# A change to a kernel

A Trainium2 kernel in raw Bass. Each change is traced through the code before it is run; then its result is given, and at the end why.

## The inputs

The reference program's inputs, by name, type and shape:

~~~text
x: float32 [32, 112, 256]
ctx_1024: float32 [32, 375, 256]
L0_attn_norm_w: float32 [256]
L0_attn_norm_b: float32 [256]
L0_attn_qkv_w: float32 [768, 256]
L0_attn_qkv_b: float32 [768]
L0_attn_proj_w: float32 [256, 256]
L0_attn_proj_b: float32 [256]
L0_xattn_w_cq: float32 [256]
L0_xattn_b_cq: float32 []
L0_xattn_w_c: float32 [256]
L0_xattn_b_c: float32 []
L0_xattn_w_q: float32 [256]
L0_xattn_b_q: float32 []
L0_xattn_W_l: float32 [256, 1024]
L0_xattn_b_l: float32 [256]
L0_ffn_gate_w: float32 [8, 256]
L0_ffn_correction_bias: float32 [8]
L0_ffn_Wg: float32 [8, 256, 128]
L0_ffn_Wu: float32 [8, 256, 128]
L0_ffn_Wd: float32 [8, 128, 256]
L0_ffn_Wg_s: float32 [256, 128]
L0_ffn_Wu_s: float32 [256, 128]
L0_ffn_Wd_s: float32 [128, 256]
~~~

## The kernel

This version passes the check below. Parts that the changes do not touch are left out, as marked.

~~~python
from contextlib import ExitStack
import numpy as np
import concourse.bass as bass
from concourse import mybir
F32 = mybir.dt.float32
F32R = mybir.dt.float32r
ALU = mybir.AluOpType
ACT = mybir.ActivationFunctionType
AX = mybir.AxisListType.X
P = 128
STREAMS = 4
LN_EPS = 1e-5
# ... lines 13 to 17 left out
def is_first(g):
    return isinstance(g, int) and g == 0
def f32(ap):
    return ap.bitcast(F32)
def decoder_layer(nc, x, ctx, ctx_t, norm_w, norm_b, qkv_wt, qk_b, v_b, proj_wt, proj_b, w_cq, b_cq, w_c, b_c,
                  w_q, b_q, wl_t, b_l, gate_t, corr, wg, wu, wd, wg_s, wu_s, wd_s, ident_in, tri8_in,
                  tri4_in, diag_in, out):
    B, L, D = x.shape
    S = ctx.shape[1]
    KB = D // P
    I = wg.shape[2]
    G = STREAMS
# ... lines 30 to 33 left out
    TOK = G * L
# ... lines 35 to 43 left out
        pe.matmul(dst, a_lo, b_hi, start=first, stop=False, **kw)
        pe.matmul(dst, a_hi, b_lo, start=False, stop=False, **kw)
        return pe.matmul(dst, a_hi, b_hi, start=False, stop=last, **kw)
    outer = ExitStack()
    with outer:
        bank = [outer.enter_context(nc.psum_tensor(f"bank{n}", [P, 512], F32)) for n in range(8)]
        ident = outer.enter_context(nc.sbuf_tensor("ident", [P, P], F32))
        held = outer.enter_context(nc.sbuf_tensor("held", [P, 1 + STREAMS], F32))
        x2_st = outer.enter_context(nc.semaphore("x2_stored"))
        def osb(name, shape, dt=F32):
            return outer.enter_context(nc.sbuf_tensor(name, shape, dt))
        def osem(name):
            return outer.enter_context(nc.semaphore(name))
# ... lines 57 to 129 left out
        def copy_logits(act, g):
            act.wait_ge(lg_mm, g + 1)
            act.activation(lgt[:, :], h_bank[0][0:2 * NEXP, :], ACT.Copy).then_inc(lgt_ok, 1)
        with ExitStack() as c1:
            def sb(name, shape, dt=F32):
                return c1.enter_context(nc.sbuf_tensor(name, shape, dt))
            def sem(name):
                return c1.enter_context(nc.semaphore(name))
# ... lines 138 to 143 stand in the diff
            wqkv_f = ctxf[:, 2:4, :, :].rearrange("p g b d -> p (g b d)").rearrange("p (k n) -> p k n", k=KB)
            wl_f = tmp_all[:, :, :].rearrange("p g (k n) -> p (g k) n", n=D)
            wqkv_hi, wqkv_lo = sb("wqkv_hi", [P, KB, 3 * D], F32R), sb("wqkv_lo", [P, KB, 3 * D], F32R)
            wp_hi, wp_lo = sb("wp_hi", [P, KB, D], F32R), sb("wp_lo", [P, KB, D], F32R)
            wl_hi, wl_lo = sb("wl_hi", [P, 4 * KB, D], F32R), sb("wl_lo", [P, 4 * KB, D], F32R)
# ... lines 149 to 154 stand in the diff
            b3, b_sum = sb("b3", [L, 3]), sb("b_sum", [L, 1])
            diag = sb("diag", [L, G, G])
            mhalf, eps, one, mone, pheld = (sb(n, [L, G]) for n in ("mhalf", "eps", "one", "mone", "pheld"))
            xt = sb("xt", [L, G, D])
            st1, mv1 = sb("st1", [L, G, 6]), sb("mv1", [L, G, 2])
            ln1 = sb("ln1", [L, 10, G])
            hh, res = h3[0:L, :, :], x2n[0:L, :, :]
            h_hi, h_lo = h3_hi0[:, :, 0:TOK], h3_lo0[:, :, 0:TOK]
            v_hi, v_lo = (v[:, :].rearrange("p (k t) -> p k t", k=KB) for v in (shared_hi, shared_lo))
            op_hi = [sb(f"op_hi{j}", [P, 512], F32R) for j in range(G)]
            op_lo = [sb(f"op_lo{j}", [P, 512], F32R) for j in range(G)]
            tmp = [tmp_all[:, j, :] for j in range(G)]
            smx, ssum, sinv = sb("smx", [P, G, 2]), sb("ssum", [P, G, 2]), sb("sinv", [P, G, 2])
# ... lines 168 to 170 left out
            cwc, rdot = sb("cwc", [L, D]), sb("rdot", [L, G])
# ... lines 172 to 179 left out
            smx2, ssum2, sinv2 = sb("smx2", [L, G]), sb("ssum2", [L, G]), sb("sinv2", [L, G])
            m4 = sb("m4", [L, G])
# ... lines 182 to 188 left out
            x4 = ctw
            x4_hi, x4_lo = cw_hi, cw_lo
            w_in, wpl_in, late_in, x_in = sem("qkv_weights_in"), sem("proj_and_l_weights_in"), sem("constants_in"), sem("x_in")
# ... lines 192 to 195 left out
            bias_mm, bias_ok = sem("bias_product"), sem("bias_ready")
            consts = sem("constants_set")
# ... lines 198 to 204 stand in the diff
            g_mm, g_hi_ok, g_lo_ok = sem("probs_proj_product"), sem("probs_proj_hi"), sem("probs_proj_lo")
            ao_mm, x1_ok, st2_ok, mv2_ok = sem("attention_out"), sem("x1_ready"), sem("ln2_stats"), sem("ln2_moments")
            r2a_ok, r2_ok, c_ok, x1b_ok = sem("ln2_var_eps"), sem("ln2_rstd"), sem("c_ready"), sem("x1_biased")
            rdot_ok = sem("row_term_ready")
# ... lines 209 to 211 left out
            s_mm, smx2_ok, exp2_ok, sinv2_ok = sem("similarity"), sem("sim_max"), sem("sim_exp"), sem("sim_inv_sum")
            m4_ok = sem("row_max_ready")
            t_a, a_hi_ok, a_lo_ok = sem("a_transposed"), sem("a_hi_ready"), sem("a_lo_ready")
            c2q_mm, c2q_ok, x3_ok = sem("c2q_product"), sem("c2q_copied"), sem("c_c2q_ready")
            t_x, x_hi_ok, x_lo_ok = sem("x23_transposed"), sem("x23_hi_ready"), sem("x23_lo_ready")
            t_m, mneg_ok, mexp_ok, minv_ok, mrow_ok = sem("m_transposed"), sem("m_max"), sem("m_exp"), sem("m_inv_sum"), sem("b_att_rows")
            t_b, b4_ok, bm_ok, q2c_mm, q2cr_ok = sem("b_att_transposed"), sem("b_att_columns"), sem("b_att_masked"), sem("q2c_product"), sem("q2c_rows")
            t_q, q2c_ok, x4_ok, x4_hi_ok, x4_lo_ok = sem("q2c_transposed"), sem("q2c_ready"), sem("x4_ready"), sem("x4_hi_ready"), sem("x4_lo_ready")
# ... lines 220 to 226 left out
            LN1_STEPS = 10
            block = c1.enter_context(nc.Block())
            @block.sync
            def _(sp):
# ... lines 231 to 283 left out
                for half, w in enumerate((wg_s, wu_s)):
                    sp.dma_start(gate_up_weights(shared_f)[:, half, :, :], w.rearrange("(k p) n -> p k n", p=P)).then_inc(shared_in, 16)
                sp.dma_start(shared_f[:, GU:GU + D], wd_s).then_inc(shared_in, 16)
                sp.wait_ge(x1_ok, G * NGRP)
                sp.wait_ge(x2_st, 16 * (NGRP - 1))
                load_norm(sp, 0)
# ... lines 290 to 302 stand in the diff
                for half in range(KB):
                    for k in range(KB):
                        last = pe.matmul(v_bank[1][:, half:half + 1], wqkv_f[:, k, 2 * D + half * P:2 * D + (half + 1) * P],
# ... lines 306 to 309 left out
                def z_q2c(g, q):
                    if q == 0:
                        pe.wait_ge(x4_lo_ok, g + 1)
                    for j in (2 * q, 2 * q + 1):
                        for k in range(KB):
                            last = mm3(pe, z_of(j), x4_hi[:, j, k, :], x4_lo[:, j, k, :], wl_hi[:, 3 * KB + k, :],
                                       wl_lo[:, 3 * KB + k, :], False, k == KB - 1, skip_group_check=True)
                    last.then_inc(z_mm, 1)
                def group(i, last_group):
# ... lines 319 to 328 stand in the diff
                        for half in range(KB):
                            q = slice(half * P, (half + 1) * P)
                            last = mm3(pe, bank[j][:, half * D:(half + 1) * D], op_hi[j][0:L, q], op_lo[j][0:L, q],
                                       op_hi[j][0:L, D:2 * D], op_lo[j][0:L, D:2 * D], True, True)
                        last.then_inc(sc_mm, 1)
                    def v_product(half):
                        pe.wait_ge(h_lo_ok, ev[G - 1])
                        n = slice(2 * D + half * P, 2 * D + (half + 1) * P)
# ... lines 337 to 350 left out
                    def attention_out(j):
                        if j == 0:
                            pe.wait_ge(v_lo_ok, KB * (i + 1))
                        pe.wait_ge(g_lo_ok, ev[j])
                        t = slice(j * L, (j + 1) * L)
                        for k in range(KB):
                            n = slice(k * D, (k + 1) * D)
                            last = mm3(pe, bank[j][0:L, 0:D], v_hi[:, k, t], v_lo[:, k, t], op_hi[j][:, n], op_lo[j][:, n],
                                       k == 0, k == KB - 1)
                        last.then_inc(ao_mm, 1)
# ... lines 361 to 372 left out
                    def similarity(j):
# ... lines 374 to 379 left out
                        last.then_inc(s_mm, 1)
                    qk_product(0)
                    qk_product(1)
                    qk_product(2)
                    qk_product(3)
                    scores(0)
# ... lines 386 to 404 stand in the diff
                    turn_c(3)
# ... lines 406 to 418 left out
                    pe.wait_ge(m4_ok, G * (i + 1))
                    pe.transpose(m_bank[0:G, 0:L], m4[:, :], ident[0:L, 0:L]).then_inc(t_m, 1)
                    for j in range(G):
                        pe.wait_ge(a_lo_ok, ev[j])
                        for b in range(NSB):
                            t = slice(b * L, (b + 1) * L)
# ... lines 425 to 430 stand in the diff
                        pe.wait_ge(x3_ok, ev[j])
                        for k in range(2 * KB):
                            last = pe.transpose(bank[j][:, k * L:(k + 1) * L], tmp[j][0:L, k * P:(k + 1) * P], ident[0:L, 0:L])
                        last.then_inc(t_x, 1)
                        if j == 0:
                            pe.transpose(m_bank[0:L, P:P + G], mrow[:, :], ident[0:G, 0:G]).then_inc(t_b, 1)
# ... lines 437 to 445 left out
                    def z_c2q(j):
# ... lines 447 to 449 left out
                        for k in range(2 * KB):
                            t = slice(k * L, (k + 1) * L)
                            mm3(pe, z_of(j), op_hi[j][:, t], op_lo[j][:, t], wl_hi[:, KB + k, :], wl_lo[:, KB + k, :], False, False,
                                skip_group_check=True)
                            if j == 0 and k == 0:
                                for h in range(KB):
                                    last = pe.transpose(m_bank[:, h * G:(h + 1) * G], q2c_row[:, h * P:(h + 1) * P], ident[0:G, 0:G])
# ... lines 457 to 466 stand in the diff
                        z_q2c(i, 0)
                        z_q2c(i, 1)
                    if last_group:
# ... lines 470 to 475 stand in the diff
                    group(i, False)
                group(NGRP - 1, True)
            @block.scalar
            def _(act):
                def residual(g):
                    act.wait_ge(x_in, 16 * (g + 1))
                    act.wait_ge(ln1_step, LN1_STEPS * (g + 1))
                    if not is_first(g):
                        act.wait_ge(x1_ok, G * g)
                    for j in range(G):
                        act.activation(res[:, j, :], xt[:, j, :], ACT.Identity, bias=ln1[:, 9, j:j + 1],
                                       scale=ln1[:, 7, j:j + 1]).then_inc(res0_ok, 1)
                def context_hi(i, j):
                    act.wait_ge(cx_in[j], 32 * (i + 1))
                    act.activation(ctxt_hi[:, j, :, 0:S], ctxtf[:, j, :, :], ACT.Copy)
                    act.activation(ctx_hi[:, j, :, :], ctxf[0:SB, j, :, :], ACT.Copy).then_inc(cx_hi_ok, 1)
# ... lines 492 to 519 stand in the diff
                        act.activation(v_hi[:, half, :], v_bank[half][:, 0:TOK], ACT.Identity,
                                       bias=v_bias[:, half:half + 1]).then_inc(v_hi_ok, 1)
                    def probs_proj_high(j):
                        act.wait_ge(g_mm, ev[j])
                        act.activation(op_hi[j][:, :], bank[j][:, :], ACT.Copy).then_inc(g_hi_ok, 1)
                    def c_high(j):
                        act.wait_ge(t_c, ev[j])
                        tc = bank[j][:, 0:KB * L].rearrange("p (k t) -> p k t", k=KB)
                        act.activation(ct[:, j, :, :], tc, ACT.Copy).then_inc(ct_ok, 1)
                        act.activation(c_hi[:, j, :, :], tc, ACT.Copy).then_inc(c_hi_ok, 1)
# ... lines 530 to 561 stand in the diff
                    for j in range(G):
                        act.wait_ge(smx2_ok, ev[j])
                        act.activation(tmp[j][0:L, 0:S], bank[j][0:L, 0:S], ACT.Exp, bias=smx2[:, j:j + 1],
                                       accum_out=ssum2[:, j:j + 1]).then_inc(exp2_ok, 1)
                    for j in range(G):
                        act.wait_ge(t_a, ev[j])
                        act.activation(op_hi[j][0:SB, 0:NSB * L], bank[j][0:SB, 0:NSB * L], ACT.Copy).then_inc(a_hi_ok, 1)
                    act.wait_ge(mneg_ok, i + 1)
                    act.activation(mexp[:, :], m_bank[0:G, 0:L], ACT.Exp, bias=mneg[:, :], accum_out=msum[:, :]).then_inc(mexp_ok, 1)
                    for j in range(G):
# ... lines 572 to 582 stand in the diff
                    if last:
                        x4_high(i)
# ... lines 585 to 605 stand in the diff
                group(NGRP - 1, True)
            @block.gpsimd
            def _(pool):
                def ln1_scalars(g):
                    pool.wait_ge(mv1_ok, G * (g + 1))
                    if not is_first(g):
# ... lines 612 to 631 left out
                def residual_bias(g):
                    for j in range(G):
                        pool.wait_ge(res0_ok, G * g + j + 1)
                        pool.tensor_tensor(res[:, j, :], res[:, j, :], pb_wide[:, :], ALU.add).then_inc(res_ok, 1)
                def context_lo(i, j):
# ... lines 637 to 649 stand in the diff
                        pool.tensor_tensor(r2a[:, j:j + 1], mv2[:, j, 1:2], eps[:, j:j + 1], ALU.add).then_inc(r2a_ok, 1)
                        pool.wait_ge(r2a_ok, ev[j])
                        pool.tensor_tensor(r2[:, j:j + 1], r2a[:, j:j + 1], mhalf[:, j:j + 1], ALU.pow).then_inc(r2_ok, 1)
                    def c_weighted(j):
                        pool.wait_ge(ct_ok, ev[j])
                        pool.tensor_tensor(pheld[:, j:j + 1], one[:, 0:1], one[:, 0:1], ALU.add)
# ... lines 656 to 666 left out
                    for j in range(G):
                        pool.wait_ge(c_ok, ev[j])
                        if j == 0:
                            pool.wait_ge(x2_st, 16 * (i + 1))
# ... lines 671 to 697 stand in the diff
                        dve.bn_aggr(mv1[:, j, :], st1[:, j, :]).then_inc(mv1_ok, 1)
                def normalise_h(g):
                    dve.wait_ge(ln1_step, LN1_STEPS * (g + 1))
                    if not is_first(g):
                        dve.wait_ge(t_h, G * g)
# ... lines 703 to 722 stand in the diff
                        dve.wait_ge(sc_mm, ev[j])
                        dve.reduce_max(smx[:, j, :], bank[j][:, :].rearrange("p (h k) -> p h k", h=KB), AX, negate=True).then_inc(smx_ok, 1)
                    def inv_sum(j):
                        dve.wait_ge(exp_ok, ev[j])
                        dve.reciprocal(sinv[:, j, :], ssum[:, j, :]).then_inc(sinv_ok, 1)
                    def probs_low(j):
# ... lines 729 to 735 stand in the diff
                        dve.wait_ge(ao_mm, ev[j])
                        dve.tensor_tensor(x1[:, j, :], bank[j][0:L, 0:D], res[:, j, :], ALU.add).then_inc(x1_ok, 1)
                    def x1_stats(j):
                        dve.wait_ge(x1_ok, ev[j])
                        dve.bn_stats(st2[:, j, :], x1[:, j, :]).then_inc(st2_ok, 1)
                    def x1_moments(j):
                        dve.wait_ge(st2_ok, ev[j])
                        dve.tensor_copy(held[0:L, 1 + j:2 + j], mhalf[:, 0:1])
                        dve.bn_aggr(mv2[:, j, :], st2[:, j, :]).then_inc(mv2_ok, 1)
                    def c_rows(j):
                        dve.wait_ge(r2_ok, ev[j])
                        dve.wait_ge(mv2_ok, ev[j])
                        dve.tensor_scalar(c[:, j, :], x1[:, j, :], mv2[:, j, 0:1], r2[:, j:j + 1], ALU.subtract, ALU.mult).then_inc(c_ok, 1)
                    def v_low(half):
                        dve.wait_ge(v_hi_ok, KB * i + half + 1)
                        dve.scalar_tensor_tensor(v_lo[:, half, :], v_bank[half][:, 0:TOK], v_bias[:, half:half + 1],
                                                 f32(v_hi[:, half, :]), ALU.add, ALU.subtract).then_inc(v_lo_ok, 1)
                    def probs_proj_low(j):
                        dve.wait_ge(g_hi_ok, ev[j])
                        dve.tensor_tensor(op_lo[j][:, :], bank[j][:, :], f32(op_hi[j][:, :]), ALU.subtract).then_inc(g_lo_ok, 1)
                    def c_low(j):
                        dve.wait_ge(c_hi_ok, ev[j])
                        dve.tensor_tensor(c_lo[:, j, :, :], bank[j][:, 0:KB * L].rearrange("p (k t) -> p k t", k=KB),
                                          f32(c_hi[:, j, :, :]), ALU.subtract).then_inc(c_lo_ok, 1)
# ... lines 760 to 836 stand in the diff
                            dve.reduce_max(mneg[:, :], m_bank[0:G, 0:L], AX, negate=True).then_inc(mneg_ok, 1)
# ... lines 838 to 843 stand in the diff
                    dve.tensor_scalar(mrow[:, :], mexp[:, :], minv[:, 0:1], None, ALU.mult).then_inc(mrow_ok, 1)
                    for j in range(G):
                        dve.wait_ge(c2q_ok, ev[j])
# ... lines 847 to 860 stand in the diff
                                          ALU.subtract).then_inc(x_lo_ok, 1)
# ... lines 862 to 880 stand in the diff
                        x2_sum(i, 0)
                        x2_sum(i, 1)
# ... lines 883 to 890 left out
                dve.memset(held[:, 0:1], 0.0).then_inc(x2_ok, PAIRS)
# ... lines 892 to 898 stand in the diff
                dve.tensor_scalar(nwq[:, :], nw[:, :], ATT_SCALE, None, ALU.mult).then_inc(nwq_ok, 1)
                dve.wait_ge(nwq_ok, 1)
                normalise_h(0)
                dve.wait_ge(w_split, QKV_SPLITS // 2)
                for k in range(KB):
                    for n, scale in qkv_parts:
                        dve.scalar_tensor_tensor(wqkv_lo[:, k, n], wqkv_f[:, k, n], scale[:, k:k + 1], f32(wqkv_hi[:, k, n]),
                                                 ALU.mult, ALU.subtract).then_inc(w_split, 1)
                dve.wait_ge(bias_mm, 1)
                dve.tensor_tensor(qk_bias[:, :], m_bank[0:L, :], qk_bias0[:, :], ALU.add).then_inc(qk_bias_ok, 1)
# ... lines 909 to 916 stand in the diff
                dve.wait_ge(late_in, 16 * LATE_LOADS)
                dve.reduce_sum(b_sum[:, :], b3[:, :], AX).then_inc(b_sum_ok, 1)
# ... lines 919 to 922 left out
                dve.tensor_tensor(gate[:, :, NEXP:2 * NEXP], gate_f[:, :, :], f32(gate[:, :, 0:NEXP]), ALU.subtract).then_inc(gate_ok, 1)
# ... lines 924 to 927 left out
        with ExitStack() as c2:
            def sb(name, shape, dt=F32):
                return c2.enter_context(nc.sbuf_tensor(name, shape, dt))
            def sem(name):
                return c2.enter_context(nc.semaphore(name))
# ... lines 933 to 1239 left out
def kernel(**inputs):
# ... lines 1241 to 1243 left out
    D = a["x"].shape[2]
# ... lines 1245 to 1266 left out
~~~

## The check

Each version is built for the chip and then run in the instruction-level simulator with its race detector on. The run must end, and the outputs must be finite and agree with the reference within bounds. A version can fail by a data race, a semaphore race, a deadlock, NaN or inf, wrong values, a read of memory that it has not written, or a refusal by the build. The simulator fills memory that was never written with NaN and refuses most reads of bytes that still belong to an earlier tile.

## Change 1, to the kernel above

~~~diff
--- before.py
+++ after.py
@@ -138,6 +138,7 @@
             v_bank = bank[6:8]
             z_bank = bank[4:6]
             m_bank = bank[6]
+            t_bank = bank[7]
             ctxf = sb("ctxf", [P, G, NSB, D])
             tmp_all = sb("tmp", [P, G, 512])
             assert 2 * NSB == 3 * KB
@@ -149,6 +150,8 @@
             nw, nb, nwq = sb("nw", [P, KB]), sb("nb", [P, KB]), sb("nwq", [P, KB])
             nb_wide = sb("nb_wide", [P, KB, L])
             qk_bias, qk_bias0 = sb("qk_bias", [L, 2 * D]), sb("qk_bias0", [L, 2 * D])
+            qk_rows, qk_row_hi = sb("qk_rows", [P, 2 * D], F32R), sb("qk_row_hi", [2, 2 * D], F32R)
+            two_ones = sb("two_ones", [P, L], F32R)
             v_bias, v_bias0 = sb("v_bias", [P, KB]), sb("v_bias0", [P, KB])
             pb_wide, bl_wide, wc_wide = sb("pb_wide", [L, D]), sb("bl_wide", [L, D]), sb("wc_wide", [L, D])
             wcq, wq = sb("wcq", [P, KB]), sb("wq", [P, KB])
@@ -198,7 +201,8 @@
             st1_ok, mv1_ok, ln1_step = sem("ln1_stats"), sem("ln1_moments"), sem("ln1_scalars")
             hh_ok, res0_ok, res_ok = sem("hh_ready"), sem("residual_scaled"), sem("residual_ready")
             t_h, h_hi_ok, h_lo_ok = sem("h_transposed"), sem("h_hi_ready"), sem("h_lo_ready")
-            qk_mm, qk_f_ok, qk_hi_ok, qk_lo_ok = sem("qk_product"), sem("qk_biased"), sem("qk_hi_ready"), sem("qk_lo_ready")
+            rows_set, rows_ok = sem("bias_rows_set"), sem("bias_rows_ready")
+            qk_mm, qk_hi_ok, qk_lo_ok = sem("qk_product"), sem("qk_hi_ready"), sem("qk_lo_ready")
             v_mm, v_hi_ok, v_lo_ok = sem("v_product"), sem("v_hi_ready"), sem("v_lo_ready")
             sc_mm, smx_ok, exp_ok, sinv_ok = sem("scores_product"), sem("scores_max"), sem("scores_exp"), sem("scores_inv_sum")
             w_hi_ok, w_lo_ok = sem("probs_hi_ready"), sem("probs_lo_ready")
@@ -290,13 +294,13 @@
                 group(NGRP - 1, True)
             @block.tensor
             def _(pe):
-                def turn_h(g):
-                    for j in range(G):
-                        pe.wait_ge(hh_ok, G * g + j + 1)
-                        for k in range(KB):
-                            t = pe.transpose(bank[j][:, k * L:(k + 1) * L], hh[:, j, k * P:(k + 1) * P], ident[0:L, 0:L])
-                        t.then_inc(t_h, 1)
-                turn_h(0)
+                def turn_h(g, j, dst):
+                    pe.wait_ge(hh_ok, G * g + j + 1)
+                    for k in range(KB):
+                        t = pe.transpose(dst[:, k * L:(k + 1) * L], hh[:, j, k * P:(k + 1) * P], ident[0:L, 0:L])
+                    t.then_inc(t_h, 1)
+                for j in range(G):
+                    turn_h(0, j, bank[j])
                 pe.wait_ge(wide, 1)
                 for k in range(KB):
                     pe.matmul(m_bank[0:L, :], nb_wide[:, k, :], wqkv_f[:, k, 0:2 * D], start=(k == 0), stop=(k == KB - 1))
@@ -319,10 +323,11 @@
                     ev = [G * i + j + 1 for j in range(G)]
                     def qk_product(j):
                         pe.wait_ge(h_lo_ok, ev[j])
+                        pe.matmul(bank[j][0:L, :], two_ones[:, :], qk_rows[:, :], start=True, stop=False)
                         for k in range(KB):
                             t = slice(j * L, (j + 1) * L)
                             last = mm3(pe, bank[j][0:L, :], h_hi[:, k, t], h_lo[:, k, t], wqkv_hi[:, k, 0:2 * D],
-                                       wqkv_lo[:, k, 0:2 * D], k == 0, k == KB - 1)
+                                       wqkv_lo[:, k, 0:2 * D], False, k == KB - 1)
                         last.then_inc(qk_mm, 1)
                     def scores(j):
                         pe.wait_ge(qk_lo_ok, ev[j])
@@ -386,19 +391,19 @@
                     scores(1)
                     scores(2)
                     scores(3)
+                    if not is_first(i):
+                        z_q2c(i - 1, 0)
+                        z_q2c(i - 1, 1)
                     v_product(0)
                     probs_proj(0)
                     v_product(1)
                     probs_proj(1)
                     probs_proj(2)
+                    attention_out(0)
                     probs_proj(3)
-                    attention_out(0)
                     attention_out(1)
                     attention_out(2)
                     attention_out(3)
-                    if not is_first(i):
-                        z_q2c(i - 1, 0)
-                        z_q2c(i - 1, 1)
                     turn_c(0)
                     turn_c(1)
                     turn_c(2)
@@ -425,6 +430,9 @@
                             last = mm3(pe, bank[j][0:L, 0:D], op_hi[j][0:SB, t], op_lo[j][0:SB, t], ctx_hi[:, j, b, :],
                                        ctx_lo[:, j, b, :], b == 0, b == NSB - 1)
                         last.then_inc(c2q_mm, 1)
+                    if not last_group:
+                        for j in range(2):
+                            turn_h(i + 1, j, t_bank[:, j * KB * L:(j + 1) * KB * L])
                     for j in range(2):
                         if j == 0:
                             pe.wait_ge(mrow_ok, i + 1)
@@ -457,10 +465,11 @@
                                 last.then_inc(t_q, 1)
                     z_c2q(0)
                     z_c2q(1)
+                    if not last_group:
+                        pe.wait_ge(h_lo_ok, G * (i + 1) + 2)
+                        for j in range(2, G):
+                            turn_h(i + 1, j, t_bank[:, (j - 2) * KB * L:(j - 1) * KB * L])
                     z_c2q(2)
-                    if not last_group:
-                        pe.wait_ge(x_lo_ok, ev[G - 1])
-                        turn_h(i + 1)
                     z_c2q(3)
                     if last_group:
                         turn_h3(pe, 0)
@@ -470,6 +479,7 @@
                         pe.wait_ge(gate_ok, 1)
                         logits(pe, 0, h3_hi0, h3_lo0)
                 pe.wait_ge(bias_ok, 2)
+                pe.wait_ge(rows_ok, 1)
                 pe.wait_ge(w_split, QKV_SPLITS)
                 group(0, False)
                 with pe.Fori(1, NGRP - 1) as i:
@@ -492,28 +502,27 @@
                 def x4_high(g):
                     act.wait_ge(x4_ok, g + 1)
                     act.activation(x4_hi[:, :, :, :], x4[:, :, :, :], ACT.Copy).then_inc(x4_hi_ok, 1)
-                def h_high(g):
-                    for j in range(G):
-                        act.wait_ge(t_h, G * g + j + 1)
-                        act.activation(h_hi[:, :, j * L:(j + 1) * L], bank[j][:, 0:KB * L].rearrange("p (k t) -> p k t", k=KB),
-                                       ACT.Copy).then_inc(h_hi_ok, 1)
+                def h_high(g, j, src):
+                    act.wait_ge(t_h, G * g + j + 1)
+                    act.activation(h_hi[:, :, j * L:(j + 1) * L], src.rearrange("p (k t) -> p k t", k=KB),
+                                   ACT.Copy).then_inc(h_hi_ok, 1)
                 def group(i, last):
                     ev = [G * i + j + 1 for j in range(G)]
                     def qk_high(j):
-                        act.wait_ge(qk_f_ok, ev[j])
-                        act.activation(op_hi[j][0:L, :], tmp[j][0:L, :], ACT.Copy).then_inc(qk_hi_ok, 1)
+                        act.wait_ge(qk_mm, ev[j])
+                        act.activation(op_hi[j][0:L, :], bank[j][0:L, :], ACT.Copy).then_inc(qk_hi_ok, 1)
                     def exps(j):
                         act.wait_ge(smx_ok, ev[j])
                         for half in range(KB):
                             n = slice(half * D, (half + 1) * D)
-                            e = act.activation(tmp[j][:, n], bank[j][:, n], ACT.Exp, bias=smx[:, j, half:half + 1],
+                            e = act.activation(bank[j][:, n], bank[j][:, n], ACT.Exp, bias=smx[:, j, half:half + 1],
                                                accum_out=ssum[:, j, half:half + 1])
                         e.then_inc(exp_ok, 1)
                     def probs_high(j):
                         act.wait_ge(sinv_ok, ev[j])
                         for half in range(KB):
                             n = slice(half * D, (half + 1) * D)
-                            w = act.activation(op_hi[j][:, n], tmp[j][:, n], ACT.Copy, scale=sinv[:, j, half:half + 1])
+                            w = act.activation(op_hi[j][:, n], bank[j][:, n], ACT.Copy, scale=sinv[:, j, half:half + 1])
                         w.then_inc(w_hi_ok, 1)
                     def v_high(half):
                         act.wait_ge(v_mm, KB * i + half + 1)
@@ -530,32 +539,31 @@
                     def c_weighted_high(j):
                         act.wait_ge(ctw_ok, ev[j])
                         act.activation(cw_hi[:, j, :, :], ctw[:, j, :, :], ACT.Copy).then_inc(cw_hi_ok, 1)
+                    qk_high(0)
+                    qk_high(1)
                     if not is_first(i):
                         x4_high(i - 1)
-                    qk_high(0)
-                    qk_high(1)
-                    context_hi(i, 3)
                     qk_high(2)
                     qk_high(3)
                     exps(0)
+                    exps(1)
                     probs_high(0)
-                    exps(1)
                     exps(2)
                     probs_high(1)
                     exps(3)
+                    v_high(0)
                     probs_high(2)
                     probs_high(3)
-                    v_high(0)
+                    probs_proj_high(0)
                     v_high(1)
-                    probs_proj_high(0)
                     probs_proj_high(1)
                     probs_proj_high(2)
                     probs_proj_high(3)
                     c_high(0)
                     c_high(1)
                     c_high(2)
+                    c_weighted_high(0)
                     c_high(3)
-                    c_weighted_high(0)
                     c_weighted_high(1)
                     c_weighted_high(2)
                     c_weighted_high(3)
@@ -572,11 +580,14 @@
                         act.wait_ge(c2q_mm, ev[j])
                         act.wait_ge(sinv2_ok, ev[j])
                         act.activation(tmp[j][0:L, 0:D], bank[j][0:L, 0:D], ACT.Copy, scale=sinv2[:, j:j + 1]).then_inc(c2q_ok, 1)
+                    if not last:
+                        for j in range(2):
+                            h_high(i + 1, j, t_bank[:, j * KB * L:(j + 1) * KB * L])
                     for j in range(G):
                         act.wait_ge(t_x, ev[j])
                         act.activation(op_hi[j][:, 0:2 * KB * L], bank[j][:, 0:2 * KB * L], ACT.Copy).then_inc(x_hi_ok, 1)
-                        if j % 2 and not last:
-                            context_hi(i + 1, j // 2)
+                        if j == 1 and not last:
+                            context_hi(i + 1, 0)
                         if j == 1 and last:
                             act.wait_ge(shared_in, 48)
                             act.activation(shared_hi[:, 0:GU + D], shared_f[:, :], ACT.Copy).then_inc(shared_hi_ok, 1)
@@ -585,21 +596,26 @@
                         h3_high(act, 0, h3_hi0)
                         copy_logits(act, 0)
                     else:
-                        h_high(i + 1)
+                        for j in range(2, G):
+                            h_high(i + 1, j, t_bank[:, (j - 2) * KB * L:(j - 1) * KB * L])
+                        residual(i + 1)
+                        context_hi(i + 1, 1)
                         context_hi(i + 1, 2)
-                        residual(i + 1)
+                        context_hi(i + 1, 3)
                 act.wait_ge(nwq_ok, 1)
                 for k in range(KB):
                     for n, scale in qkv_parts:
                         act.activation(wqkv_hi[:, k, n], wqkv_f[:, k, n], ACT.Copy, scale=scale[:, k:k + 1]).then_inc(w_split, 1)
+                for j in range(G):
+                    h_high(0, j, bank[j][:, 0:KB * L])
                 context_hi(0, 0)
-                h_high(0)
                 context_hi(0, 1)
                 residual(0)
                 act.wait_ge(wpl_in, 32)
                 act.activation(wp_hi[:, :, :], wp_f[:, :, :], ACT.Copy)
                 act.activation(wl_hi[:, :, :], wl_f[:, :, :], ACT.Copy).then_inc(w2_hi_ok, 1)
                 context_hi(0, 2)
+                context_hi(0, 3)
                 group(0, False)
                 with act.Fori(1, NGRP - 1) as i:
                     group(i, False)
@@ -637,13 +653,16 @@
                     pool.wait_ge(cx_hi_ok, G * i + j + 1)
                     pool.tensor_tensor(ctxt_lo[:, j, :, 0:S], ctxtf[:, j, :, :], f32(ctxt_hi[:, j, :, 0:S]), ALU.subtract)
                     pool.tensor_tensor(ctx_lo[:, j, :, :], ctxf[0:SB, j, :, :], f32(ctx_hi[:, j, :, :]), ALU.subtract).then_inc(cx_lo_ok, 1)
+                def x4_low(g):
+                    pool.wait_ge(x4_hi_ok, g + 1)
+                    pool.tensor_tensor(x4_lo[:, :, :, :], x4[:, :, :, :], f32(x4_hi[:, :, :, :]), ALU.subtract).then_inc(x4_lo_ok, 1)
                 def group(i, last):
                     ev = [G * i + j + 1 for j in range(G)]
-                    for j in range(G):
-                        pool.wait_ge(qk_hi_ok, ev[j])
-                        pool.tensor_tensor(op_lo[j][0:L, :], tmp[j][0:L, :], f32(op_hi[j][0:L, :]), ALU.subtract).then_inc(qk_lo_ok, 1)
+                    context_lo(i, 1)
+                    if not is_first(i):
+                        x4_low(i - 1)
+                    residual_bias(i)
                     context_lo(i, 2)
-                    residual_bias(i)
                     context_lo(i, 3)
                     def rstd2(j):
                         pool.wait_ge(mv2_ok, ev[j])
@@ -671,27 +690,28 @@
                         pool.tensor_tensor(x2b[:, j, :], x1[:, j, :], bl_wide[:, :], ALU.add).then_inc(x1b_ok, 1)
                     if not last:
                         ln1_scalars(i + 1)
+                        pool.wait_ge(x3_ok, ev[G - 1])
                         context_lo(i + 1, 0)
-                        context_lo(i + 1, 1)
                     else:
                         rstd3(pool, 0)
+                        x4_low(i)
                 pool.wait_ge(consts, 6)
                 ln1_scalars(0)
                 pool.wait_ge(late_in, 16 * LATE_LOADS)
                 context_lo(0, 0)
-                context_lo(0, 1)
                 group(0, False)
                 with pool.Fori(1, NGRP - 1) as i:
                     group(i, False)
                 group(NGRP - 1, True)
             @block.vector
             def _(dve):
+                def ln1_stats(g, j):
+                    if j == 0:
+                        dve.wait_ge(x_in, 16 * (g + 1))
+                        if not is_first(g):
+                            dve.wait_ge(ln1_step, LN1_STEPS * g)
+                    dve.bn_stats(st1[:, j, :], xt[:, j, :]).then_inc(st1_ok, 1)
                 def ln1_moments(g):
-                    dve.wait_ge(x_in, 16 * (g + 1))
-                    if not is_first(g):
-                        dve.wait_ge(ln1_step, LN1_STEPS * g)
-                    for j in range(G):
-                        dve.bn_stats(st1[:, j, :], xt[:, j, :]).then_inc(st1_ok, 1)
                     dve.wait_ge(st1_ok, G * (g + 1))
                     dve.tensor_copy(held[0:L, 0:1], mhalf[:, 0:1])
                     for j in range(G):
@@ -703,20 +723,16 @@
                     for j in range(G):
                         dve.tensor_scalar(hh[:, j, :], xt[:, j, :], mv1[:, j, 0:1], ln1[:, 6, j:j + 1], ALU.subtract,
                                           ALU.mult).then_inc(hh_ok, 1)
-                def x4_low(g):
-                    dve.wait_ge(x4_hi_ok, g + 1)
-                    dve.tensor_tensor(x4_lo[:, :, :, :], x4[:, :, :, :], f32(x4_hi[:, :, :, :]), ALU.subtract).then_inc(x4_lo_ok, 1)
                 def x2_sum(g, q):
                     dve.wait_ge(x1b_ok, G * (g + 1))
                     dve.wait_ge(z_mm, PAIRS * g + q + 1)
                     dve.tensor_tensor(x2b[:, 2 * q:2 * q + 2, :], z_bank[q][0:L, :].rearrange("p (g d) -> p g d", g=2),
                                       x2b[:, 2 * q:2 * q + 2, :], ALU.add).then_inc(x2_ok, 1)
-                def h_low(g):
-                    for j in range(G):
-                        dve.wait_ge(h_hi_ok, G * g + j + 1)
-                        t = slice(j * L, (j + 1) * L)
-                        dve.tensor_tensor(h_lo[:, :, t], bank[j][:, 0:KB * L].rearrange("p (k t) -> p k t", k=KB),
-                                          f32(h_hi[:, :, t]), ALU.subtract).then_inc(h_lo_ok, 1)
+                def h_low(g, j, src):
+                    dve.wait_ge(h_hi_ok, G * g + j + 1)
+                    t = slice(j * L, (j + 1) * L)
+                    dve.tensor_tensor(h_lo[:, :, t], src.rearrange("p (k t) -> p k t", k=KB),
+                                      f32(h_hi[:, :, t]), ALU.subtract).then_inc(h_lo_ok, 1)
                 def group(i, last):
                     ev = [G * i + j + 1 for j in range(G)]
                     def score_max(j):
@@ -729,7 +745,7 @@
                         dve.wait_ge(w_hi_ok, ev[j])
                         for half in range(KB):
                             n = slice(half * D, (half + 1) * D)
-                            w = dve.scalar_tensor_tensor(op_lo[j][:, n], tmp[j][:, n], sinv[:, j, half:half + 1], f32(op_hi[j][:, n]),
+                            w = dve.scalar_tensor_tensor(op_lo[j][:, n], bank[j][:, n], sinv[:, j, half:half + 1], f32(op_hi[j][:, n]),
                                                          ALU.mult, ALU.subtract)
                         w.then_inc(w_lo_ok, 1)
                     def x1_sum(j):
@@ -760,77 +776,90 @@
                     def c_weighted_low(j):
                         dve.wait_ge(cw_hi_ok, ev[j])
                         dve.tensor_tensor(cw_lo[:, j, :, :], ctw[:, j, :, :], f32(cw_hi[:, j, :, :]), ALU.subtract).then_inc(cw_lo_ok, 1)
-                    def qk_biased(j):
-                        dve.wait_ge(qk_mm, ev[j])
-                        dve.tensor_tensor(tmp[j][0:L, :], bank[j][0:L, :], qk_bias[:, :], ALU.add).then_inc(qk_f_ok, 1)
-                    qk_biased(0)
-                    qk_biased(1)
-                    qk_biased(2)
-                    qk_biased(3)
-                    score_max(0)
-                    if not is_first(i):
-                        x4_low(i - 1)
-                    inv_sum(0)
-                    score_max(1)
-                    score_max(2)
-                    probs_low(0)
-                    inv_sum(1)
-                    score_max(3)
-                    inv_sum(2)
-                    probs_low(1)
-                    inv_sum(3)
-                    probs_low(2)
-                    v_low(0)
-                    probs_low(3)
-                    v_low(1)
-                    probs_proj_low(0)
-                    probs_proj_low(1)
-                    probs_proj_low(2)
-                    probs_proj_low(3)
-                    dve.wait_ge(res_ok, G * (i + 1))
-                    x1_sum(0)
-                    x1_sum(1)
-                    x1_stats(0)
-                    x1_stats(1)
-                    x1_moments(0)
-                    x1_sum(2)
-                    x1_moments(1)
-                    x1_sum(3)
-                    x1_stats(2)
-                    c_rows(0)
-                    x1_moments(2)
-                    x1_stats(3)
-                    c_rows(1)
-                    x1_moments(3)
-                    c_low(0)
-                    c_rows(2)
-                    c_rows(3)
-                    if not is_first(i):
-                        x2_sum(i - 1, 0)
-                    c_low(1)
-                    c_low(2)
-                    c_low(3)
-                    c_weighted_low(0)
-                    c_weighted_low(1)
-                    c_weighted_low(2)
-                    if not is_first(i):
-                        x2_sum(i - 1, 1)
-                    c_weighted_low(3)
-                    for j in range(G):
-                        dve.wait_ge(s_mm, ev[j])
-                        dve.reduce_max(smx2[:, j:j + 1], bank[j][0:L, 0:S], AX, negate=True).then_inc(smx2_ok, 1)
+                    def qk_low(j):
+                        dve.wait_ge(qk_hi_ok, ev[j])
+                        dve.tensor_tensor(op_lo[j][0:L, :], bank[j][0:L, :], f32(op_hi[j][0:L, :]), ALU.subtract).then_inc(qk_lo_ok, 1)
+                    def row_term(j):
                         dve.wait_ge(c_ok, ev[j])
                         if j:
                             dve.wait_ge(rdot_ok, ev[j - 1])
                         dve.scalar_tensor_tensor(cwc[:, :], c[:, j, :], 1.0, wc_wide[:, :], ALU.mult, ALU.mult,
                                                  accum_out=rdot[:, j:j + 1]).then_inc(rdot_ok, 1)
-                    for j in range(G):
-                        dve.wait_ge(smx2_ok, ev[j])
-                        dve.wait_ge(rdot_ok, ev[j])
-                        dve.scalar_tensor_tensor(m4[:, j:j + 1], rdot[:, j:j + 1], b_sum[:, 0:1], smx2[:, j:j + 1], ALU.add,
-                                                 ALU.subtract).then_inc(m4_ok, 1)
-                        dve.wait_ge(exp2_ok, ev[j])
-                        dve.reciprocal(sinv2[:, j:j + 1], ssum2[:, j:j + 1]).then_inc(sinv2_ok, 1)
+                    def sim_max(j):
+                        dve.wait_ge(s_mm, ev[j])
+                        dve.reduce_max(smx2[:, j:j + 1], bank[j][0:L, 0:S], AX, negate=True).then_inc(smx2_ok, 1)
+                    qk_low(0)
+                    qk_low(1)
+                    qk_low(2)
+                    qk_low(3)
+                    score_max(0)
+                    score_max(1)
+                    inv_sum(0)
+                    score_max(2)
+                    inv_sum(1)
+                    probs_low(0)
+                    score_max(3)
+                    inv_sum(2)
+                    if not is_first(i):
+                        x2_sum(i - 1, 0)
+                    probs_low(1)
+                    inv_sum(3)
+                    if not is_first(i):
+                        x2_sum(i - 1, 1)
+                    v_low(0)
+                    probs_low(2)
+                    probs_low(3)
+                    probs_proj_low(0)
+                    v_low(1)
+                    probs_proj_low(1)
+                    probs_proj_low(2)
+                    dve.wait_ge(res_ok, G * (i + 1))
+                    x1_sum(0)
+                    x1_stats(0)
+                    probs_proj_low(3)
+                    x1_moments(0)
+                    x1_sum(1)
+                    x1_stats(1)
+                    x1_sum(2)
+                    x1_moments(1)
+                    c_rows(0)
+                    x1_stats(2)
+                    x1_sum(3)
+                    x1_moments(2)
+                    c_rows(1)
+                    x1_stats(3)
+                    c_low(0)
+                    x1_moments(3)
+                    c_rows(2)
+                    c_rows(3)
+                    c_low(1)
+                    c_weighted_low(0)
+                    c_low(2)
+                    c_weighted_low(1)
+                    c_low(3)
+                    c_weighted_low(2)
+                    c_weighted_low(3)
+                    row_term(0)
+                    row_term(1)
+                    sim_max(0)
+                    if not last:
+                        ln1_stats(i + 1, 0)
+                    sim_max(1)
+                    if not last:
+                        ln1_stats(i + 1, 1)
+                    sim_max(2)
+                    if not last:
+                        ln1_stats(i + 1, 2)
+                    sim_max(3)
+                    if not last:
+                        ln1_stats(i + 1, 3)
+                        ln1_moments(i + 1)
+                    row_term(2)
+                    row_term(3)
+                    dve.wait_ge(smx2_ok, ev[G - 1])
+                    dve.wait_ge(rdot_ok, ev[G - 1])
+                    dve.scalar_tensor_tensor(m4[:, :], rdot[:, :], b_sum[:, 0:1], smx2[:, :], ALU.add,
+                                             ALU.subtract).then_inc(m4_ok, G)
                     for j in range(G):
                         if j == 1:
                             dve.wait_ge(t_m, i + 1)
@@ -838,6 +867,11 @@
                         dve.wait_ge(a_hi_ok, ev[j])
                         dve.tensor_tensor(op_lo[j][0:SB, 0:NSB * L], bank[j][0:SB, 0:NSB * L], f32(op_hi[j][0:SB, 0:NSB * L]),
                                           ALU.subtract).then_inc(a_lo_ok, 1)
+                        if j == 1:
+                            dve.wait_ge(exp2_ok, ev[G - 1])
+                            dve.reciprocal(sinv2[:, :], ssum2[:, :]).then_inc(sinv2_ok, G)
+                    if not last:
+                        normalise_h(i + 1)
                     dve.wait_ge(mexp_ok, i + 1)
                     dve.reciprocal(minv[:, :], msum[:, :]).then_inc(minv_ok, 1)
                     dve.wait_ge(minv_ok, i + 1)
@@ -847,14 +881,15 @@
                         dve.tensor_tensor(tmp[j][0:L, D:2 * D], tmp[j][0:L, 0:D], c[:, j, :], ALU.mult).then_inc(x3_ok, 1)
                         if j == 0 and last:
                             moments3(dve, 0)
-                        elif j == 0:
-                            ln1_moments(i + 1)
                         if j == 1:
                             dve.wait_ge(t_b, i + 1)
                             dve.tensor_copy(b4[:, :], m_bank[0:L, P:P + G]).then_inc(b4_ok, 1)
                             dve.wait_ge(b4_ok, i + 1)
                             dve.tensor_tensor(bm[:, :, :], diag[:, :, :], b4[:, :].unsqueeze(2).to_broadcast([L, G, G]),
                                               ALU.mult).then_inc(bm_ok, 1)
+                    if not last:
+                        for j in range(2):
+                            h_low(i + 1, j, t_bank[:, j * KB * L:(j + 1) * KB * L])
                     for j in range(G):
                         dve.wait_ge(x_hi_ok, ev[j])
                         dve.tensor_tensor(op_lo[j][:, 0:2 * KB * L], bank[j][:, 0:2 * KB * L], f32(op_hi[j][:, 0:2 * KB * L]),
@@ -862,19 +897,17 @@
                         if j == 1:
                             dve.wait_ge(q2c_mm, i + 1)
                             dve.tensor_copy(q2c_row[:, :], m_bank[0:G, D:2 * D]).then_inc(q2cr_ok, 1)
-                    if not last:
-                        normalise_h(i + 1)
                     dve.wait_ge(t_q, i + 1)
                     dve.tensor_copy(q2c[:, :, :], m_bank[:, 0:KB * G].rearrange("p (k g) -> p k g", k=KB)).then_inc(q2c_ok, 1)
                     if not last:
-                        h_low(i + 1)
+                        for j in range(2, G):
+                            h_low(i + 1, j, t_bank[:, (j - 2) * KB * L:(j - 1) * KB * L])
                     dve.wait_ge(q2c_ok, i + 1)
                     for k in range(KB):
                         w = dve.tensor_tensor(x4[:, :, k, :], ct[:, :, k, :], q2c[:, k, :].unsqueeze(2).to_broadcast([P, G, L]), ALU.mult)
                     w.then_inc(x4_ok, 1)
                     if last:
                         normalise3(dve, 0)
-                        x4_low(i)
                         h3_low(dve, 0, h3_hi0, h3_lo0)
                         dve.wait_ge(shared_hi_ok, 1)
                         dve.tensor_tensor(shared_lo[:, 0:GU + D], shared_f[:, :], f32(shared_hi[:, 0:GU + D]), ALU.subtract).then_inc(shared_lo_ok, 1)
@@ -892,7 +925,13 @@
                 dve.wait_ge(x2_ok, PAIRS)
                 dve.memset(f32(ctxt_hi[:, :, :, S:SP_]), 0.0).then_inc(consts, 1)
                 dve.memset(f32(ctxt_lo[:, :, :, S:SP_]), 0.0).then_inc(consts, 1)
+                dve.memset(f32(qk_rows[:, :]), 0.0).then_inc(rows_set, 1)
+                dve.memset(f32(two_ones[:, :]), 0.0).then_inc(rows_set, 1)
+                dve.wait_ge(rows_set, 2)
+                dve.memset(f32(two_ones[0:2, :]), 1.0).then_inc(rows_set, 1)
                 dve.wait_ge(consts, 6)
+                for j in range(G):
+                    ln1_stats(0, j)
                 ln1_moments(0)
                 dve.wait_ge(w_in, 16 * QKV_LOADS)
                 dve.tensor_copy(nb_wide[:, :, :], nb[:, :].unsqueeze(2).to_broadcast([P, KB, L])).then_inc(wide, 1)
@@ -909,8 +948,14 @@
                 dve.tensor_tensor(v_bias[:, :], v_bank[1][:, 0:KB], v_bias0[:, :], ALU.add).then_inc(bias_ok, 1)
                 dve.wait_ge(qk_bias_ok, 1)
                 dve.tensor_scalar(qk_bias[:, 0:D], qk_bias[:, 0:D], ATT_SCALE, None, ALU.mult).then_inc(bias_ok, 1)
-                h_low(0)
                 dve.wait_ge(bias_ok, 2)
+                dve.tensor_copy(qk_row_hi[:, :], qk_bias[0:2, :]).then_inc(rows_set, 1)
+                dve.wait_ge(rows_set, 4)
+                dve.tensor_tensor(qk_rows[0:2, :], qk_bias[0:2, :], f32(qk_row_hi[:, :]), ALU.subtract).then_inc(rows_set, 1)
+                dve.wait_ge(rows_set, 5)
+                dve.tensor_copy(qk_rows[0:1, :], f32(qk_row_hi[0:1, :])).then_inc(rows_ok, 1)
+                for j in range(G):
+                    h_low(0, j, bank[j][:, 0:KB * L])
                 dve.wait_ge(w2_hi_ok, 1)
                 dve.tensor_tensor(wp_lo[:, :, :], wp_f[:, :, :], f32(wp_hi[:, :, :]), ALU.subtract).then_inc(w2_split, 1)
                 dve.tensor_tensor(wl_lo[:, :, :], wl_f[:, :, :], f32(wl_hi[:, :, :]), ALU.subtract).then_inc(w2_split, 1)
~~~

### Trace

1. Hunks in order.
- `t_bank = bank[7]`, which is also `v_bank[1]`.
- New `qk_rows`, `qk_row_hi`, `two_ones`; semaphores `rows_set`, `rows_ok`; `qk_f_ok` removed.
- PE: `turn_h(g, j, dst)`; a bias matmul opens `qk_product`; `z_q2c(i-1)` and `attention_out(0)` move earlier; `turn_h(i+1)` runs in two pairs through `t_bank`.
- ACT: `h_high(g, j, src)`; `qk_high` reads `bank[j]`; `exps` writes PSUM in place; `context_hi` and `residual` reordered.
- Pool: takes `x4_low`, loses the q/k low part.
- DVE: takes `qk_low`; `ln1_stats` split out; `m4` and `sinv2` batched with increments of G; `normalise_h` moved earlier; `h_low` in two pairs; setup builds the bias rows.

2. Bias rows. The memsets take `rows_set` to 2, then the ones to 3, `qk_row_hi` to 4 and the low row to 5. The waits are 2, 4 and 5. `rows_ok` follows, and PE has `pe.wait_ge(rows_ok, 1)`. Could `qk_bias` still be unscaled? `dve.wait_ge(bias_ok, 2)` stands before the first copy, and one of those two increments is the scaling. Row 0 holds hi, row 1 holds lo, and the other 126 rows are zero in both operands, so the product is hi + lo on every token. `start=True` sits on this matmul and `mm3` then gets `False`, which is the accumulate rule. Closed.

3. In-place exponentials. ACT writes `bank[j]` in fp32; the Trainium skill's PSUM page allows ScalarE writes of 4-byte dtypes. DVE's maximum is complete at `smx_ok`. `probs_high` waits `sinv_ok`, which follows `exp_ok`. `probs_low` waits `w_hi_ok`. Each handover of bank j is by semaphore. The wait of `probs_proj` is left out; its body is unchanged. `tmp` is no longer written before the similarity exponential, so its alias `wl_f` is overwritten later than before.

4. q/k path. `qk_high(j)` waits `qk_mm`, `qk_low(j)` waits `qk_hi_ok`, and `scores` waits `qk_lo_ok`. The last old readers of `op_hi[j]` and `op_lo[j]` are the `z_c2q` matmuls, earlier on PE than `qk_product`. Closed by `qk_mm`.

5. `x4_low` on Pool. `x4` is `ctw` and `x4_lo` is `cw_lo`. Can group i's `c_weighted` overwrite them early? It waits `ct_ok`, from `c_high`, from `t_c`, from `turn_c`, which PE now issues after `z_q2c(i-1)`; that waits `x4_lo_ok`. The chain closes. In the last group `x4_low` follows `rstd3`, which depends on `moments3`, earlier on DVE than `x4`; no cycle.

6. Attention order. `attention_out(0)` needs `v_lo_ok` at 2(i+1), hence `v_low(1)`, which stands after `probs_proj_low(0)`. PE has issued `probs_proj(0)` and `v_product(1)` by then, and ACT reaches `v_high(1)` after `probs_proj_high(0)`. DVE's `x1_sum(0)` before `probs_proj_low(3)` needs only `attention_out(0)`, issued before `probs_proj(3)`. No cycle.

7. Batched counts. `m4_ok` rises by 4 and PE waits 4(i+1). `sinv2_ok` rises by 4, and each `ev[j]` wait is met by that one increment. DVE waits `exp2_ok` at `ev[3]` first; ACT issues all four exponentials before the `a_hi` copies. `m4` waits all `smx2_ok` and `rdot_ok`. Closed.

8. LN1 and context. `ln1_stats(i+1, 0)` waits x and `ln1_step` 10(i+1). `normalise_h(i+1)` waits `t_h` 4(i+1) before overwriting `hh`. `context_hi` runs 0, 1, 2, 3 on ACT and `context_lo` in the same order on Pool, so the counters keep their meaning. The sync engine's load lines are left out. The old ACT queue already blocked on context 3 before `qk_high(2)`, so nothing printed makes the earlier wait circular.

9. `t_bank` between its two fills, middle trip i = 1, G = 4. First fill: `hh_ok` 9 and 10, `t_h` 9 and 10. Second fill: PE waits `h_lo_ok` 10, so `h_low` of j = 0 and 1 has finished and columns may be reused. Next `v_product(1)` waits `h_lo_ok` 12. Before the first fill, `attention_out` waited for both `v_low` reads of bank 7. Between fills everything is ordered.

10. `t_bank` within a fill. PE runs `turn_h(2, 0, ...)` into columns 0 to KB*L of bank 7 and raises `t_h` to 9. ACT's `h_high` for j = 0 passes `act.wait_ge(t_h, G * g + j + 1)` and reads those columns. PE goes on to `turn_h(2, 1, ...)`, columns KB*L to 2*KB*L of the same bank, whose only wait is `pe.wait_ge(hh_ok, G * g + j + 1)`. Does anything order that write against ACT's read? `hh_ok` comes from DVE's `normalise_h`, which has no wait on `h_hi_ok`. Nothing orders them. The bytes are disjoint, but both use all 128 partitions of one bank.

11. The Trainium skill's PSUM page says that a TensorE write and a ScalarE read in one bank and quadrant collide even at disjoint columns, and that two reads by ScalarE and VectorE collide too. The second fill repeats the pattern: after `turn_h(2, 2, ...)` raises `t_h` to 11, ACT reads while PE writes j = 3. `h_low(j=2)`, released by `h_hi_ok` 11, may also read bank 7 while ACT's `h_high(j=3)` reads it.

12. Is such sharing present elsewhere? The old `turn_h` gave each j its own bank. `z_mm` is raised once per pair, when the whole z bank is finished. The printed `m_bank` handovers (`mneg_ok`, `mexp_ok` through `mrow_ok`) go one engine at a time. The pair in `t_bank` departs from this. Setup still uses `bank[j]`, so the first exposure is at the end of group 0, with `turn_h(1, 0)` and `turn_h(1, 1)`.

13. Deadlock around the new placement. DVE issues `normalise_h(i+1)` before `mrow`; PE's transposes need only that. ACT reaches `h_high` after the c2q copies, and DVE reaches `h_low` 0 and 1 after the x3 loop, whose `t_b` PE raises after `turn_h`. PE's wait on `h_lo_ok` follows `z_c2q(1)`. No loop appears.

14. Weighing. Values, counts and byte orders hold. The two q/k arrays and `two_ones` add a few KiB per partition, and the total cannot be formed. The fault met first is the unordered PE write beside ACT's read of bank 7, followed by the ACT and DVE reads. It is unordered in every non-last group. The remaining doubt is whether the check sees a bank conflict on disjoint columns; if it does, it should report a race at the end of group 0. The forecast is a data race by PSUM bank.

Verdict before the run: it fails with a data race (chance of passing: 42 in 100).

### Result

The version failed with a data race.

~~~text
PsumBankConflict: PSUM bank conflict (core 0): Activation READ(bank7) and the earlier PE WRITE(bank7) both use PSUM bank 7, partitions 0-31, and nothing orders them: the earlier instruction is PE instruction #259 and engine Activation is only synchronized with PE instructions through #257.
Prior Instruction I-516 :  PE Matmult out=[dt.float32@bank7_set+336:[[512, 128], [1, 112]]] in=[dt.float32@ident_set:[[128, 112], [1, 112]], dt.float32@h3_set+384:[[1024, 112], [1, 128]]] start_tensor_calc=True stop_tensor_calc=True is_transpose=True tile_size=(128, 128) tile_position=(0, 0)  update:S[h_transposed]++1
Current Instruction I-1625 : ACT Activation wait:S[h_transposed]>=5 out=[dt.float32r@h3_hi0_set:[[1024, 128], [512, 2], [1, 112]]] in=[dt.float32@bank7_set:[[512, 128], [1, 224]], 0, 1, 0] func=ActivationFunctionType.Copy  update:S[h_hi_ready]++1
~~~

## Trying a fix

Steps 10 and 11 found this. PE #259 wrote offset 336, the j = 1 half, while I-1625 read 224 columns after h_transposed reached 5. Both ACT and DVE must wait for the pair's last count; splitting banks is impossible because all eight are assigned.

~~~diff
--- before.py
+++ after.py
@@ -504,5 +504,5 @@
                     act.activation(x4_hi[:, :, :, :], x4[:, :, :, :], ACT.Copy).then_inc(x4_hi_ok, 1)
                 def h_high(g, j, src):
-                    act.wait_ge(t_h, G * g + j + 1)
+                    act.wait_ge(t_h, G * g + 2 * (j // 2) + 2)
                     act.activation(h_hi[:, :, j * L:(j + 1) * L], src.rearrange("p (k t) -> p k t", k=KB),
                                    ACT.Copy).then_inc(h_hi_ok, 1)
@@ -730,5 +730,5 @@
                                       x2b[:, 2 * q:2 * q + 2, :], ALU.add).then_inc(x2_ok, 1)
                 def h_low(g, j, src):
-                    dve.wait_ge(h_hi_ok, G * g + j + 1)
+                    dve.wait_ge(h_hi_ok, G * g + 2 * (j // 2) + 2)
                     t = slice(j * L, (j + 1) * L)
                     dve.tensor_tensor(h_lo[:, :, t], src.rearrange("p (k t) -> p k t", k=KB),
~~~

For group 1, ACT waits for 6 and then 8 on `t_h`, and DVE waits for the same counts on `h_hi_ok`. Bank 7 thus passes whole from PE to ACT to DVE; PE's `h_lo_ok` wait and the next `v_product(1)` close both reuses. PE needs no high part between the two transposes of a pair, so no cycle appears. Space and totals stay unchanged. A hidden fault in the many reordered steps or left-out load waits is the main risk. Chance of passing: 73 in 100.

The patched version passed the check.

The run confirms that waiting for the pair's last count clears the conflict; the patched version was not run on a chip. The patch cures the fault and gives up overlap between a pair's items. It also adds order in setup, where `bank[j]` already separates them. "splitting banks is impossible because all eight are assigned" is false as reasoning: `t_bank` itself shares an assigned bank, `v_bank[1]`. The DVE hunk was not tested alone.

## Why change 1 failed

The deciding rule is the bank and quadrant rule of the Trainium skill's PSUM page: disjoint bytes in one bank do not separate two engines. Before the change, `turn_h` gave each j its own `bank[j]`, so raising `t_h` after each item was enough.

A run on a chip could go wrong where the two overlap in time: for such overlaps that page measured an error status and wrong data. This kernel on a chip: not run.

The trace in hindsight. The forecast was right. Step 10 decided it, and step 14 placed it at the end of group 0. Step 9 is wrong in one detail: `attention_out` waits for both `v_low` steps, but only `v_low(1)` reads bank 7, since `v_low(0)` reads `v_bank[0]`, which is bank 6; its conclusion that the first fill is ordered after that read stands. Step 6 is wrong to say that `x1_sum(0)` needs only `attention_out(0)`: `dve.wait_ge(res_ok, G * (i + 1))` stands just before it, and now also before `probs_proj_low(3)`, so Pool's `residual_bias(i)` and the steps before it on Pool must come first. Its conclusion of no cycle agrees with the patched version, which ended its run with the same order. The result settles step 14's doubt: the checker does report disjoint columns of one bank. Step 11's second fault, DVE `h_low` reading bank 7 beside ACT `h_high`, follows from the code but is not in the message; the patched version closes it with the pair's count on `h_hi_ok`. Steps 5 and 12 rest partly on left-out bodies, such as `rstd3` and part of the `m_bank` use.

To carry over. When a change moves per-item PSUM outputs from separate banks into column ranges of one bank, check that no consumer is released by an item's semaphore while another engine may still use that bank and quadrant.
